# A change to a kernel

A Trainium2 kernel in raw Bass. Each change is traced through the code before it is run; then its result is given, and at the end why.

## The inputs

The reference program's inputs, by name, type and shape:

~~~text
x: float32 [8, 256, 512]
ctx_2048: float32 [8, 256, 512]
L0_attn_Wq: float32 [512, 2048]
L0_attn_Wk: float32 [512, 512]
L0_attn_Wv: float32 [512, 512]
L0_attn_Wo: float32 [2048, 512]
L0_attn_bo: float32 [512]
L0_xattn_ssm_kernel: float32 [32, 512]
L0_xattn_D: float32 [32]
L0_ffn_w_gate_up: float32 [4096, 512]
L0_ffn_w_proj: float32 [512, 2048]
~~~

## The kernel

This version passes the check below. Parts that the changes do not touch are left out, as marked.

~~~python
import itertools
from contextlib import ExitStack
import concourse.bass as bass
import numpy as np
from concourse import mybir
F32 = mybir.dt.float32
# ... lines 7 to 12 stand in the diff
AX_XY = mybir.AxisListType.XY
ABSMAX = bass.bass_isa.ReduceOp.absmax
P = 128
B, S, D = 8, 256, 512
TT = S // P
DB = D // P
NH, NG, DH = 32, 8, 64
REP = NH // NG
KV = NG * DH
HALF = DH // 2
K_UNITS = KV // (2 * P)
UNITS = K_UNITS + NG
LATE = 3
EARLY = UNITS - LATE
KEY_UNITS = {0: 0, 5: 1}
QUERY_UNITS = {n: g for g, n in enumerate(n for n in range(UNITS) if n not in KEY_UNITS)}
UNIT_OF_KEYS = {j: n for n, j in KEY_UNITS.items()}
UNIT_OF_QUERIES = {g: n for n, g in QUERY_UNITS.items()}
CB = NH * DH // P
CAUSAL = S + P
HM, HD = 32, 8
ND = HD // 2
NP = HD * ND + HD // 2
WRAP = HD + ND - 1
LB = D // P
HID = 4 * D
HB = HID // P
GROUP = 64
AHEAD = 4
SHARES = B - 1
WQT = 7
GUT, FIRST_GUT = 5, 2
FIRST_PT, PT_OF_BLOCK = 4, 2
# ... lines 46 to 65 left out
def decoder_layer(nc, x, ctx_pairs, wq, wk, wv, wo, bo, kern, dcoef, w_gu, w_p, rope_cos, rope_sin, key_bias, query_bias,
                  ident, out):
    x2_d = nc.dram_tensor("x2_scratch", (B * S, D), F32).ap()
    halves_d = nc.dram_tensor("unit_halves", (UNITS, 4, HALF, REP, S), F16).ap()
    kpad_d = nc.dram_tensor("kernel_padded", (HM, P + D), F32).ap()
    guq_d = nc.dram_tensor("gate_up_ternary", (2 * HID, D), BF16).ap()
    pq_d = nc.dram_tensor("proj_ternary", (D, HID), BF16).ap()
# ... lines 73 to 81 left out
    with ExitStack() as stack:
        def sem(name):
            return stack.enter_context(nc.semaphore(name))
# ... lines 85 to 90 left out
        ln_mv = sb("ln_mv", [P, TT, 2])
# ... lines 92 to 97 left out
        with ExitStack() as p1:
# ... lines 99 to 102 left out
            xin = sb1("xin", [P, TT, D])
# ... lines 104 to 106 left out
            xres = sb1("xres", [P, TT, D])
# ... lines 108 to 115 left out
            region_o = sb1("region_o", [P, CB * D])
            v_s = sb1("v_s", [P, TT, KV])
            sum_ones = sb1("sum_ones", [P, SQ])
            region_c = sb1("region_c", [P, 3 * REP * CAUSAL + 2 * S])
            bo_s = sb1("bo_s", [P, D])
            rinv = sb1("rinv", [P, S // SQ])
            wmax = sb1("wmax", [P, SCALES])
            wmax_piece = sb1("wmax_piece", [P, O_PIECES // 2])
            wmax_row = sb1("wmax_row", [P, O_PIECES])
            wtop = sb1("wtop", [P, SCALES])
            wpow = sb1("wpow", [P, SCALES])
            winv = sb1("winv", [P, SCALES])
            wscale = sb1("wscale", [P, SCALES])
            cap_scale = sb1("cap_scale", [P, Q_PIECES])
            dist_scale = sb1("dist_scale", [P, Q_PIECES])
            undo_o = sb1("undo_o", [P, 1])
            dcol = sb1("dcol", [HM, 1])
            gthr = sb1("gthr", [P, WQT, 512 // GROUP])
            gscale = sb1("gscale", [P, WQT, 512 // GROUP], BF16)
            key_sum = sb1("key_sum", [P, 2, REP, P])
            w_bf = sb1("w_bf", [P, WQT, 512], BF16)
            wffn = sb1("wffn", [P, WQT, 512])
        with ExitStack() as p2:
            sb2 = sb_in(p2)
            x2r = sb2("x2r", [P, B * TT, D])
            hbuf = sb2("hbuf", [P, 2 * TT, D])
            ln2_var = sb2("ln2_var", [P, B * TT])
            ln2_rstd = sb2("ln2_rstd", [P, B * TT])
            kv = sb2("kv", [P, 2, LB * B, NP])
            cpair = sb2("cpair", [P, AHEAD, LB * B, WRAP])
            toep = sb2("toep", [P, AHEAD, D])
            outT = sb2("outT", [P, LB, B, HM, HD])
            with ExitStack() as p2a:
                sb2a = sb_in(p2a)
                qT = sb2a("qT", [P, LB, B, HM, WRAP])
# ... lines 151 to 158 stand in the diff
                silu = sb3("silu", [P, 2, 2 * S])
                odd_halves = sb3("odd_halves", [P, 2 * DB, S], F16)
                token_halves = sb3("token_halves", [P, TT, 2, D], F16)
                sqsum = sb3("sqsum", [P, 2, 2 * S])
                sumT = sb3("sumT", [P, S])
                mean = sb3("mean", [P, S // SQ])
                rms = sb3("rms", [P, S // SQ])
                rmsT = sb3("rmsT", [P, S])
                ones = sb3("ones", [P, P])
                square = toep[:, 0:2, :]
                pairs = cpair[:].rearrange("p a c n -> p (a c n)").bitcast(F16)
                even_hi, even_lo = [pairs[:, v * DB * S:(v + 1) * DB * S].rearrange("p (k s) -> p k s", k=DB) for v in range(2)]
                even_halves = pairs[:, 0:2 * DB * S].rearrange("p (k s) -> p k s", k=2 * DB)
                h3_halves = (even_halves, odd_halves)
                h3_hi, h3_lo = (even_hi, odd_halves[:, 0:DB]), (even_lo, odd_halves[:, DB:])
                tail_hi, tail_lo = [guT[:, k, :].bitcast(F16).rearrange("p (c s) -> p c s", c=HB) for k in range(2)]
                hn_lo = kv[:].rearrange("p a c n -> p (a c n)").bitcast(F16)[:, 0:HB * S].rearrange("p (c s) -> p c s", c=HB)
        hT_hi, hT_lo = hT_halves[:, 0:DB], hT_halves[:, DB:]
        row_halves = parts[:, RING - 1].rearrange("p a h s -> p (a h s)").bitcast(F16).rearrange("p (i v d) -> p i v d", i=TT, v=2)
        wq_raw = region_o[:].rearrange("p (k n) -> p k n", k=DB)
        wo_parts = region_o[:].bitcast(F16).rearrange("p (c v r n) -> p c v r n", v=2, c=O_PIECES, n=D)
        wo_hi = [wo_parts[:, c, 0] for c in range(O_PIECES)]
        wo_lo = [wo_parts[:, c, 1] for c in range(O_PIECES)]
        wo_slots = region_o[:].rearrange("p (c r n) -> p c r n", c=O_PIECES, n=D)
        wo_raw = ([wo_slots[:, c + O_SHIFT] for c in range(O_PIECES - O_SHIFT)]
                  + [wffn[:, 2 * c + 2:2 * c + 4, :] for c in range(O_SHIFT)])
        wk_raw = region_c[:, 0:DB * KV].rearrange("p (k n) -> p k n", k=DB)
        wv_raw = region_c[:, DB * KV:2 * DB * KV].rearrange("p (k n) -> p k n", k=DB)
        scores_end = 3 * REP * CAUSAL
        sc = region_c[:, 0:scores_end].rearrange("p (n c) -> p n c", n=3)
        rsumT = region_c[:, scores_end + S:]
        sc_first = sc[:, :, 0:REP * S].rearrange("p n (h s) -> p n h s", h=REP)
# ... lines 191 to 194 left out
        kpad = ctx_lo[0:HM, CB // 2:].rearrange("p c s -> p (c s)").bitcast(F32)[:, 0:P + D]
# ... lines 196 to 270 left out
        pv_filled = sem("pv_filled")
        sums_filled = sem("sums_filled")
        rsum_turned = sem("rsum_turned")
        rsum_inverted = sem("rsum_inverted")
        rsum_done = sem("rsum_done")
        ctx_hi_done = sem("ctx_hi_done")
        ctx_lo_done = sem("ctx_lo_done")
        pv_free = sem("pv_free")
        wo_filled = sem("wo_filled")
        wo_undone = sem("wo_undone")
        x2_ready = sem("x2_ready")
        x2_mv_done = sem("x2_mv_done")
        x2_stored = sem("x2_stored")
        w_rounded = sem("w_rounded")
        quant_step = sem("quant_step")
        spread_done = sem("spread_done")
        quant_stored = sem("quant_stored")
        x2r_in = [sem(f"x2r_in{n}") for n in range(2)]
        tern_in = sem("tern_in")
        qT_free = sem("qT_free")
        qT_last_free = sem("qT_last_free")
        h2_done = sem("h2_done")
        t2_filled = sem("t2_filled")
        qT_done = sem("qT_done")
        toep_in = [sem(f"toep_in{p}") for p in range(AHEAD)]
        kv_ready = sem("kv_ready")
        y_filled = sem("y_filled")
        y_first_filled = sem("y_first_filled")
        y_free = sem("y_free")
        halved = sem("halved")
        mix_done = sem("mix_done")
        ones_done = sem("ones_done")
        first_staged = sem("first_staged")
# ... lines 304 to 309 stand in the diff
        h3_hi_done = sem("h3_hi_done")
        h3_lo_done = sem("h3_lo_done")
        h3_in = sem("h3_in")
        up_filled = sem("up_filled")
        silu_done = sem("silu_done")
        hid_done = sem("hid_done")
        square_done = sem("square_done")
        sqsum_done = sem("sqsum_done")
        sqsum_joined = sem("sqsum_joined")
        sum_filled = sem("sum_filled")
        sum_turned = sem("sum_turned")
        rms_turned = sem("rms_turned")
        mean_done = sem("mean_done")
        rms_done = sem("rms_done")
        hn_done = sem("hn_done")
        hn_hi_done = sem("hn_hi_done")
        hn_lo_done = sem("hn_lo_done")
        down_filled = sem("down_filled")
        y_done = sem("y_done")
        out_stored = sem("out_stored")
        N_ROPE = 2
        FIRST_QUANT_STORES, QUANT_STORES = 16 * (1 + FIRST_PT), 16 * (1 + WQT - GUT)
        FIRST_LOADS, LOADS = 16 * (1 + FIRST_PT // PT_OF_BLOCK), 16 * 2
        STEPS = NG + 2
# ... lines 334 to 339 stand in the diff
        PLACED_K, PLACED_Q = 16 * 3, 16 * 2
        QUANT_STEPS = 11
        THRESHOLDS, DIGITS = 4, 8
        TURN = 512
        GU_TURNS = 2 * HID // TURN
        TURNS = GU_TURNS + HID // TURN
        SC_BANKS, PV_BANKS, SUM_BANK, WO_BANKS = (0, 1, 2), (3, 6), 7, (4, 5)
        def unit_bank(n):
            return SC_BANKS[(n + 2) % 3] if n < EARLY else WO_BANKS[(n - EARLY) % 2]
        FIRST_BANKS = (2, 0, 1, 5, 6, 3, 4, 5, 4, 5)
        AHEAD_BANKS = (4, 5, 4)
        def pv_bank(g):
            return PV_BANKS[g % 2]
        STORES = UNITS // 2
        X2_BANKS, X2_EARLY = SC_BANKS, (B - 1) * TT
        X2_LOADS = (range(0, 6), range(6, X2_EARLY))
        X2_BEHIND_OUTPUT = {3: range(0, 3), 5: range(8, 11), 6: range(11, X2_EARLY)}
        X2_BEHIND_VALUES = {6: range(3, 5), 7: range(5, 8)}
        X2_BEHIND_NORMALISE = {4: range(0, 4), 5: range(4, 7), 6: range(7, 9), 7: range(9, X2_EARLY)}
        def x2_bank(n):
            return X2_BANKS[n % 3] if n < X2_EARLY else (PV_BANKS[1], SUM_BANK)[n - X2_EARLY]
        def turned_x2(n):
            heads = slice(n % TT * (HM // TT), (n % TT + 1) * (HM // TT))
            return (bank[:, x2_bank(n), :].rearrange("p (l h r) -> p l h r", l=LB, r=HD), qT[:, :, n // TT, heads, :])
        LAST_X2 = B * TT - 1
        passed = sem("passed")
        def wait_apart(eng, signal, value):
            eng.wait_ge(signal, value)
            eng.sem_inc(passed, 1)
        block = stack.enter_context(nc.Block())
        @block.sync
        def _(sp):
            def load_x(b):
# ... lines 373 to 417 left out
            sp.dma_start(kpad[:, P:P + D], kern).then_inc(kern_in, 16)
# ... lines 419 to 470 left out
            def load_head(h, p):
                src = bass.AP(kpad_d.tensor, h * (P + D) + 1, [[1, P], [1, D]])
# ... lines 473 to 501 left out
                store_x2(b - 1)
                late_units(b)
                store_ffn(b - 1)
                next_share(b)
                next_inputs(b)
            store_x2(B - 3)
            late_units(B - 2)
            store_ffn(B - 3)
            next_share(B - 2)
            next_residual(B - 2, 4 * TT * (B - 2) + 2 * TT)
            turn_rows(B - 1)
            place_early(B - 1)
            store_x2(B - 2)
            place_units(B - 1, range(EARLY, EARLY + 1))
            next_residual(B - 1, 4 * TT * (B - 1) + 2 * TT)
            for n in range(EARLY + 1, UNITS):
                place_units(B - 1, range(n, n + 1))
            def load_x2(n):
                tiles = slice(X2_LOADS[n].start, X2_LOADS[n].stop)
                rows = x2_d[tiles.start * P:tiles.stop * P]
                sp.dma_start(x2r[:, tiles, :], rows.rearrange("(n p) d -> p n d", p=P)).then_inc(x2r_in[n], 16)
            sp.wait_ge(unit_filled, UNITS * B)
            for n in range(2):
                load_x2(n)
            for h in range(AHEAD):
                load_head(h, h)
            store_ffn(SHARES - 1)
            with sp.Fori(0, HM // AHEAD - 1) as n:
                for p in range(AHEAD):
                    sp.wait_ge(y_filled, AHEAD * n + p + 1)
                    load_head(AHEAD * n + p + AHEAD, p)
            def turn_halves(b, p):
                for i in range(TT):
# ... lines 535 to 551 stand in the diff
            for i in range(TT):
                sp.wait_ge(y_done, TT * (B - 1) + i + 1)
                sp.dma_start(out_t[B - 1, :, i, :], x2r[:, TT * (B - 1) + i, :]).then_inc(out_stored, 16)
            sp.wait_ge(out_stored, 16 * (B - 1 + TT))
        @block.tensor
        def _(pe):
            def split_product(dst, pairs, first, last):
                n = len(pairs)
                for k, ((lh, ll), (rh, rl)) in enumerate(pairs):
                    pe.matmul(dst, lh, rh, start=first and k == 0, stop=False)
                    pe.matmul(dst, lh, rl, start=False, stop=False)
                    mm = pe.matmul(dst, ll, rh, start=False, stop=last and k == n - 1)
                return mm
            def turn(b, i, to=0):
                pe.wait_ge(ln_done, TT * b + i + 1)
                for k in range(DB):
                    mm = pe.transpose(bank[:, to + i, k * P:(k + 1) * P], xin[:, i, k * P:(k + 1) * P], ident_s[:])
                mm.then_inc(t_filled, 1)
            def feature_tile(dst, col):
                return split_product(dst, [((w_hi[:, k, col:col + P], w_lo[:, k, col:col + P]), (hT_hi[:, k, :], hT_lo[:, k, :]))
                                           for k in range(DB)], True, True)
            def project(b, n, first=False, to=None, between=None):
                if n == 0 and not first and to is None:
                    pe.wait_ge(hT_in, 16 * TT * (b - 1))
                elif n == 0:
                    pe.wait_ge(hT_lo_done, TT * (b + 1))
                elif to is not None and n == 2:
                    pe.wait_ge(unit_turned, UNITS * b + 1)
                elif first and n in (6, 7):
                    pe.wait_ge(v_ready, n - 5)
                elif first and n >= 8:
                    pe.wait_ge(unit_turned, n - 1)
                elif not first and 3 <= n < EARLY:
# ... lines 585 to 684 left out
            def turn_x2(n):
# ... lines 686 to 688 left out
                for k in range(LB):
# ... lines 690 to 787 left out
            def convolve(h, n):
                pe.wait_ge(kv_ready, h + 1)
                convolve_some(n, slice(0, B), range(LB)).then_inc(y_filled, 1)
# ... lines 791 to 805 left out
            with pe.Fori(1, HM // AHEAD - 1) as q:
# ... lines 807 to 809 left out
            for n in range(AHEAD - 1):
                pe.wait_ge(y_free, HM - AHEAD + n - 1)
                convolve(HM - AHEAD + n, n)
            def turn_out_tile(i, to):
                for k in range(LB):
                    mm = pe.transpose(bank[:, to + i, k * P:(k + 1) * P], stage[:, k, i * P:(i + 1) * P], ident_s[:])
                mm.then_inc(to_filled, 1)
# ... lines 817 to 851 left out
                        for k in range(DB):
                            pe.matmul(dst, guT[:, k, col:col + P], h3_hi[p][:, k, :], start=(k == 0), stop=False)
                            mm = pe.matmul(dst, guT[:, k, col:col + P], h3_lo[p][:, k, :], start=False, stop=(k == DB - 1))
                mm.then_inc(up_filled, 1)
            def sum_squares(b, p, tail=False):
                pe.wait_ge(sqsum_joined, b + 1)
                if not tail:
                    pe.wait_ge(y_done, TT * b)
                pe.matmul(bank[:, 0 if tail else 4, 0:S], ones[:], sqsum[:, p, 0:S], start=True, stop=True).then_inc(sum_filled, 1)
            def down(b, last=False, tail=False):
                hi, lo, to = (tail_hi, tail_lo, 6) if tail else (hn_hi, hn_lo, 4)
                for c in range(HB):
                    if c == TAIL_SUM_AT and last:
                        sum_squares(b + 1, 1, tail=True)
                    if c % 4 == 0:
                        pe.wait_ge(hn_lo_done, 4 * b + c // 4 + 1)
                    for i in range(TT) if not tail or c < TAIL_BOTH else ():
                        pe.matmul(bank[:, to + i, :], hi[:, c, i * P:(i + 1) * P], pT[:, c, :], start=(c == 0), stop=False)
                        mm = pe.matmul(bank[:, to + i, :], lo[:, c, i * P:(i + 1) * P], pT[:, c, :], start=False,
                                       stop=(c == HB - 1))
                        if c == HB - 1:
                            mm.then_inc(down_filled, 1)
                for i in range(TT) if tail else ():
                    for c in range(TAIL_BOTH, HB):
                        pe.matmul(bank[:, to + i, :], hi[:, c, i * P:(i + 1) * P], pT[:, c, :], start=False, stop=False)
                        mm = pe.matmul(bank[:, to + i, :], lo[:, c, i * P:(i + 1) * P], pT[:, c, :], start=False,
                                       stop=(c == HB - 1))
                    mm.then_inc(down_filled, 1)
            def ffn(b, p, first=False, last=False, turned=True):
                for n in range(HB // 2):
                    if first and n == 0:
                        first_up()
                    else:
# ... lines 885 to 891 stand in the diff
                if not first:
                    down(b - 1, last)
            pe.wait_ge(y_free, HM - 2)
            pe.wait_ge(kv_ready, HM)
            convolve_some(AHEAD - 1, slice(0, 1), range(LB)).then_inc(y_first_filled, 1)
            pe.wait_ge(y_free, HM - 1)
            pe.wait_ge(first_staged, 1)
            turn_out_tile(0, FIRST_OUT)
            pe.wait_ge(first_mixed, 2)
            convolve_some(AHEAD - 1, slice(1, B), (3,))
            pe.wait_ge(staged, 1)
            turn_out_tile(1, FIRST_OUT)
            convolve_some(AHEAD - 1, slice(1, B), (2, 1))
            turn_h3_tile(0, 0, FIRST_TURN3)
            convolve_some(AHEAD - 1, slice(1, B), (0,)).then_inc(y_filled, 1)
            turn_h3_tile(0, 1, FIRST_TURN3)
            pe.wait_ge(tern_in, 16 * TURNS)
            ffn(0, 0, first=True, turned=False)
            pe.wait_ge(ones_done, 1)
            ffn(1, 1, turned=False)
            with pe.Fori(1, B // 2 - 1) as i:
                ffn(2 * i, 0)
                ffn(2 * i + 1, 1)
            ffn(B - 2, 0)
            ffn(B - 1, 1, last=True)
            down(B - 1, tail=True)
        @block.scalar
        def _(act):
            def high(b, i, at=0):
                act.wait_ge(t_filled, TT * b + i + 1)
                act.activation(hT_hi[:, :, i * P:(i + 1) * P], bank[:, at + i, :].rearrange("p (k s) -> p k s", k=DB),
                               ACT.Copy, scale=ACT_SCALE).then_inc(hT_hi_done, 1)
            def take_values(b, i):
# ... lines 925 to 930 left out
            def sum_wo_rows(c):
                act.wait_ge(wo_in[c], 16)
                n = WO_BY_ROWS.index(c)
# ... lines 934 to 951 left out
            def high_unit(b, n, first=False):
# ... lines 953 to 955 left out
                act.copy(halves[:, n % 2, 0], parts[:, n % RING, 0]).then_inc(unit_hi_done, 1)
            def round_share(f):
                act.wait_ge(wffn_in, LOADS * f + FIRST_LOADS)
                act.copy(w_bf[:], wffn[:]).then_inc(w_rounded, 1)
            def spread(f, what, dst, step, tiles):
                act.wait_ge(quant_step, QUANT_STEPS * f + step)
                act.copy(dst[:, tiles].rearrange("p t (n c) -> p t n c", c=GROUP),
# ... lines 963 to 997 left out
            def take_x2(n):
                act.wait_ge(t2_filled, n + 1)
                src, dst = turned_x2(n)
                act.copy(dst[:, :, :, 0:HD], src)
                act.copy(dst[:, :, :, HD:WRAP], src[:, :, :, 0:WRAP - HD]).then_inc(qT_free, 1)
# ... lines 1003 to 1074 left out
                        high_unit(1, step - 7)
                    if step == NG + 1:
                        for c in range(O_SHIFT):
                            high_wo(c)
                high_ctx(0, NG - 1, True)
                high_wo(O_SHIFT)
                for n in range(len(AHEAD_BANKS), EARLY):
                    for c in range(2 * n - 3, 2 * n - 1):
                        if c < O_PIECES:
                            high_wo(c)
                    if n == EARLY - 2:
                        for tiles in HALVES:
                            spread(0, gthr, w_cut, THRESHOLDS, tiles)
                    if n == EARLY - 1:
                        act.wait_ge(wo_lo_done, O_PIECES)
                        for tiles in HALVES:
                            spread(0, gscale, w_by, THRESHOLDS, tiles)
                    high_unit(1, n)
            first_batch()
            with act.Fori(1, B - 1) as b:
                attend(b)
            last_batch()
            act.wait_ge(quant_stored, QUANT_STORES * (SHARES - 1) + FIRST_QUANT_STORES)
            for n in range(TURNS):
                act.wait_ge(y_filled, n * (HM // TURNS) + 2)
                if n:
                    act.wait_ge(tern_in, 16 * n)
                if n < GU_TURNS:
                    rows = slice(n * TURN, (n + 1) * TURN)
                    act.dma_start_transpose(guT[:, :, rows], guq_d[rows]).then_inc(tern_in, 16)
                else:
                    cols = slice((n - GU_TURNS) * TURN, (n - GU_TURNS + 1) * TURN)
                    act.dma_start_transpose(pT[:, cols.start // P:cols.stop // P, :], pq_d[:, cols]).then_inc(tern_in, 16)
# ... lines 1108 to 1113 stand in the diff
                    act.activation(h3_hi[p][:, :, i * P:(i + 1) * P], bank[:, at + i, :].rearrange("p (k s) -> p k s", k=DB),
                                   ACT.Copy, scale=ACT_SCALE).then_inc(h3_hi_done, 1)
            def square_of(b, p, n, first):
                act.wait_ge(hid_done, HB // 2 * b + n + 1)
                if n >= 2 or not first:
                    act.wait_ge(sqsum_done, HB // 2 * b + n - 1)
                act.activation(square[:, n % 2], hid[:, p, 2 * n:2 * n + 2, :].rearrange("p a s -> p (a s)"),
                               ACT.Square).then_inc(square_done, 1)
            def high_hidden(b, p, q, hi=hn_hi):
                act.wait_ge(hn_done, 4 * b + q + 1)
# ... lines 1124 to 1131 stand in the diff
                    if first and n == FIRST_OUT_AT - 1:
                        act.wait_ge(mix_done, HM + 1)
                        stage_out(b + 1)
                    if n:
# ... lines 1136 to 1141 stand in the diff
                if not first and not last:
                    for i in range(TT):
                        act.wait_ge(h3_done, TT * (b + 1) + i + 1)
                        act.activation(token_halves[:, i, 0], hbuf[:, i, :], ACT.Copy, scale=ACT_SCALE).then_inc(h3_hi_done, 1)
            def stage_first(i):
                heads = slice(i * (HM // TT), (i + 1) * (HM // TT))
                act.copy(stage.rearrange("p l (h r) -> p l h r", r=HD)[:, :, heads, :],
                         outT[:, :, 0, heads, :]).then_inc((first_staged, staged)[i], 1)
            act.wait_ge(mix_done, HM // TT + 1)
            stage_first(0)
            act.wait_ge(first_mixed, 3)
            stage_first(1)
            high3(0, 0, FIRST_TURN3)
            act.activation(first_silu[:], ident_s[:, 0:1], ACT.Silu)
            act.wait_ge(y_free, HM)
            ffn(0, 0, first=True)
            ffn(1, 1)
            with act.Fori(1, B // 2 - 1) as i:
                ffn(2 * i, 0)
                ffn(2 * i + 1, 1)
            ffn(B - 2, 0)
            ffn(B - 1, 1, last=True)
            for q in range(4):
                high_hidden(B - 1, 1, q, tail_hi)
        @block.vector
        def _(dve):
            def statistics(src, i, n, mv):
                dve.bn_stats(ln_stats[:, i, :], src).then_inc(ln_step, 1)
                wait_apart(dve, ln_step, 2 * n + 1)
                dve.bn_aggr(mv, ln_stats[:, i, :]).then_inc(ln_step, 1)
            def standardise(dst, src, i, n, done):
                dve.wait_ge(rstd_done, n + 1)
                dve.tensor_scalar(dst, src, ln_mv[:, i, 0:1], ln_rstd[:, i:i + 1], ALU.subtract, ALU.mult).then_inc(done, 1)
            def prepare(b, at):
                dve.wait_ge(xin_in, 16 * (b + 1))
                for i in range(TT):
                    statistics(xin[:, i, :], i, at + i, ln_mv[:, i, :])
# ... lines 1179 to 1215 left out
            def output(b, i, dst=None):
# ... lines 1217 to 1219 left out
                scratch = ctx32[:].rearrange("p a h s -> p (a h s)")[:, i * D:(i + 1) * D]
                dve.scalar_tensor_tensor(scratch, bank[:, WO_BANKS[i], :], undo_o[:], bo_s[:], ALU.mult, ALU.add
                                         ).then_inc(wo_undone, 1)
                dve.wait_ge(wo_undone, TT * b + i + 1)
                dve.tensor_tensor(xres[:, i, :] if dst is None else dst, xres[:, i, :], scratch, ALU.add).then_inc(x2_ready, 1)
# ... lines 1225 to 1270 left out
            def largest_of_wo(c):
                n = WO_BY_MAX.index(c)
# ... lines 1273 to 1283 left out
            def statistics_of_x2(i, at):
                statistics(xres[:, i, :], i, at + i, x2_mv[:, i, :])
            def find_thresholds(f):
                base = QUANT_STEPS * f
                dve.wait_ge(w_rounded, f + 1)
                dve.tensor_reduce(gthr[:], w_bf[:].rearrange("p t (n c) -> p t n c", c=GROUP), AX_X, ALU.add,
# ... lines 1290 to 1300 left out
            def find_below(f):
                base = QUANT_STEPS * f + THRESHOLDS
                dve.wait_ge(quant_step, base + 1)
                dve.tensor_tensor(w_cut, w_bf[:], w_cut, ALU.add).then_inc(quant_step, 1)
# ... lines 1305 to 1308 left out
            def scale_digits(f, part):
# ... lines 1310 to 1316 left out
                else:
                    dve.tensor_tensor(w_ternary, w_bf[:], w_by, ALU.add).then_inc(quant_step, 1)
# ... lines 1319 to 1358 left out
            def standardise_x2(n):
# ... lines 1360 to 1368 left out
                dve.tensor_scalar(hbuf[:, n % (2 * TT), :], x2r[:, n, :], ln2_mv[:, n, 0:1], ln2_rstd[:, n:n + 1],
                                  ALU.subtract, ALU.mult).then_inc(h2_done, 1)
            def last_batch():
# ... lines 1372 to 1390 left out
                for i in range(TT):
                    output(b, i, x2r[:, X2_EARLY + i, :])
                for i in range(TT):
                    dve.wait_ge(x2_ready, TT * b + i + 1)
                    n = X2_EARLY + i
                    statistics(x2r[:, n, :], i, (2 * B - 1) * TT + i, ln2_mv[:, n, :])
                for n in range(X2_EARLY, B * TT):
                    standardise_x2(n)
            def first_batch():
# ... lines 1400 to 1432 left out
                dve.tensor_tensor(kpad[:, P:P + 1], kpad[:, P:P + 1], dcol[:], ALU.add).then_inc(kpad_step, 1)
# ... lines 1434 to 1495 left out
            def mix(h, p, first=False):
                dve.wait_ge(y_filled, h + 1)
                mix_behind(h, p, slice(0, LB * B))
                if not first:
                    dve.wait_ge(mix_done, h)
                mix_ahead(h, p, slice(0, LB * B)).then_inc(y_free, 1)
            def views(h, p, b):
                y = bank[:, 4 * p:4 * p + 4, :].rearrange("p l (b x) -> p (l b) x", b=B)
                q = qT[:, :, :, bass.ds(h, 1), :].rearrange("p l b a r -> p (l b) (a r)")
                return y[:, b], q[:, b], prod[:, p, b]
            def windows(v, offset, by):
                return bass.AP(v.tensor, v.offset + offset, [*v.ap[0:-1], *by])
            def mix_behind(h, p, b):
                y, q, slots = views(h, p, b)
                behind = ND * HD
                same = windows(q, 0, [[0, ND - 1], [1, HD]])
                dve.tensor_tensor(windows(slots, behind + 1, [[HD + 1, ND - 1], [1, HD]]), windows(y, HD, [[HD, ND - 1], [1, HD]]),
                                  same, ALU.mult)
                opposite = windows(y, ND * HD, [[1, ND]])
                dve.tensor_tensor(windows(slots, behind, [[HD + 1, ND]]), opposite, windows(q, ND, [[1, ND]]), ALU.mult)
                dve.tensor_tensor(windows(slots, HD * HD - ND, [[1, ND]]), opposite, windows(q, 0, [[1, ND]]), ALU.mult)
            def mix_ahead(h, p, b):
                y, q, slots = views(h, p, b)
                ahead = [[HD, ND], [1, HD]]
                return dve.tensor_tensor(windows(slots, 0, ahead), windows(y, 0, ahead), windows(q, 0, [[1, ND], [1, HD]]), ALU.mult)
            def gather(h, p, b=slice(0, LB * B), terms=ND):
                if terms == ND:
                    dve.wait_ge(halved, h + 1)
                slots = views(h, p, b)[2]
                out = outT[:, :, :, bass.ds(h, 1), :].rearrange("p l b a r -> p (l b) (a r)")[:, b]
                return dve.tensor_reduce(out, windows(slots, 0, [[1, HD], [HD, terms]]), AX_X, ALU.add)
            mix(0, 0, first=True)
            mix(1, 1, first=True)
            gather(0, 0).then_inc(mix_done, 1)
            with dve.Fori(1, HM // 2 - 1) as hp:
                for p in range(2):
                    mix(2 * hp + p, p)
                    gather(2 * hp + p - 1, 1 - p).then_inc(mix_done, 1)
            mix(HM - 2, 0)
            def residual_tile(b, i, at=OUT):
                tok = x2r[:, bass.ds(TT * b + i, 1), :].rearrange("p a d -> p (a d)")
                dve.wait_ge(to_filled, TT * b + i + 1)
                dve.tensor_tensor(tok, bank[:, at + i, :], tok, ALU.add).then_inc(x3_done, 1)
                wait_apart(dve, x3_done, TT * b + i + 1)
                statistics(tok, i, 2 * B * TT + TT * b + i, ln_mv[:, i, :])
# ... lines 1541 to 1546 stand in the diff
                    standardise(hbuf[:, i, :], tok, i, B + 3 + b, h3_done)
            def low3(b, p, at=OUT):
                for i in range(TT):
                    dve.wait_ge(h3_hi_done, TT * b + i + 1)
                    dve.scalar_tensor_tensor(h3_lo[p][:, :, i * P:(i + 1) * P], bank[:, at + i, :].rearrange("p (k s) -> p k s", k=DB),
                                             ACT_SCALE, h3_hi[p][:, :, i * P:(i + 1) * P], ALU.mult, ALU.subtract
                                             ).then_inc(h3_lo_done, 1)
            def gated(b, p, n):
                dve.wait_ge(silu_done, HB // 2 * b + n + 1)
                dve.scalar_tensor_tensor(hid[:, p, 2 * n:2 * n + 2, :].rearrange("p a s -> p (a s)"), bank[:, 2 + n % 2, :],
                                         1.0 / ACT_SCALE, silu[:, n % 2], ALU.mult, ALU.mult).then_inc(hid_done, 1)
            def mean_square(b, at=4):
                dve.wait_ge(sum_filled, b + 1)
                dve.transpose(sumT[:], bank[:, at, 0:S]).then_inc(sum_turned, 1)
                wait_apart(dve, sum_turned, b + 1)
                dve.tensor_scalar(mean[:], sumT[:].rearrange("p (n c) -> p n c", c=SQ)[:, :, 0], 1.0 / (HID * ACT_SCALE ** 2),
                                  RMS_EPS / ACT_SCALE ** 2, ALU.mult, ALU.add).then_inc(mean_done, 1)
            def spread_rms(b):
                wait_apart(dve, rms_done, b + 1)
                dve.transpose(rmsT[:], rms[:].unsqueeze(2).to_broadcast([P, S // SQ, SQ])).then_inc(rms_turned, 1)
            def scaled(b, p, q):
                if q == 0:
                    dve.wait_ge(rms_turned, b + 1)
                    dve.wait_ge(square_done, HB // 2 * (b + 1))
                h = hid[:, p, 4 * q:4 * q + 4, :]
                dve.tensor_tensor(h, h, rmsT[:].unsqueeze(1).to_broadcast([P, 4, S]), ALU.mult).then_inc(hn_done, 1)
            def low_hidden(b, p, q, hi=hn_hi, lo=hn_lo):
                dve.wait_ge(hn_hi_done, 4 * b + q + 1)
                rows = slice(4 * q, 4 * q + 4)
                dve.tensor_tensor(lo[:, rows, :], hid[:, p, rows, :], hi[:, rows, :], ALU.subtract).then_inc(hn_lo_done, 1)
            def finish(b, at=4):
                for i in range(TT):
                    tok = x2r[:, bass.ds(TT * b + i, 1), :].rearrange("p a d -> p (a d)")
                    dve.wait_ge(down_filled, TT * b + i + 1)
                    dve.scalar_tensor_tensor(tok, bank[:, at + i, :], 1.0 / ACT_SCALE, tok, ALU.mult, ALU.add).then_inc(y_done, 1)
            def ffn(b, p, first=False, last=False):
                for n in range(HB // 2):
                    if first and n == FIRST_OUT_AT + 1:
                        residual(b + 1)
                    if first and n == FIRST_OUT_AT + 2:
                        residual_standardised(b + 1)
                    if first and n == FIRST_TURN3_AT + 1:
                        low3(b + 1, 1 - p)
                    if n == 2 and not first:
                        spread_rms(b - 1)
                    if not first and 2 <= n < 6:
                        scaled(b - 1, 1 - p, n - 2)
                    gated(b, p, n)
                    if first and n == 0:
                        gather(HM - 2, 0, others)
                        gather(HM - 1, 1, others).then_inc(mix_done, 2)
                        dve.wait_ge(mix_done, HM + 1)
                        dve.memset(ones[:], 1.0).then_inc(ones_done, 1)
                    if not first and 2 <= n < 6:
                        low_hidden(b - 1, 1 - p, n - 2)
# ... lines 1602 to 1608 stand in the diff
                        dve.wait_ge(h3_hi_done, TT * (b + 1) + i + 1)
                        dve.scalar_tensor_tensor(token_halves[:, i, 1], hbuf[:, i, :], ACT_SCALE, token_halves[:, i, 0],
                                                 ALU.mult, ALU.subtract).then_inc(h3_lo_done, 1)
                if not (first or last):
                    finish(b - 1)
            one, others = slice(0, LB * B, B), slice(1, LB * B)
            gather(HM - 3, 1, one).then_inc(first_mixed, 1)
            dve.wait_ge(y_first_filled, 1)
            mix_behind(HM - 1, 1, one)
            dve.wait_ge(first_mixed, 1)
            mix_ahead(HM - 1, 1, one).then_inc(first_mixed, 1)
            dve.wait_ge(first_mixed, 2)
            gather(HM - 1, 1, one, terms=HD)
            gather(HM - 2, 0, one, terms=HD).then_inc(first_mixed, 1)
            residual_tile(0, 0, FIRST_OUT)
            residual_tile(0, 1, FIRST_OUT)
            for i in range(TT):
                standardise(hbuf[:, i, :], x2r[:, i, :], i, B + 2 + i, h3_done)
            low3(0, 0, FIRST_TURN3)
            gather(HM - 3, 1, others).then_inc(mix_done, 1)
            dve.wait_ge(y_filled, HM)
            mix_behind(HM - 1, 1, others)
            dve.wait_ge(mix_done, HM - 1)
            mix_ahead(HM - 1, 1, others).then_inc(y_free, 1)
            ffn(0, 0, first=True)
            ffn(1, 1)
            with dve.Fori(1, B // 2 - 1) as i:
                ffn(2 * i, 0)
                ffn(2 * i + 1, 1)
            ffn(B - 2, 0)
            ffn(B - 1, 1, last=True)
            mean_square(B - 1, at=0)
            spread_rms(B - 1)
# ... lines 1642 to 1648 left out
        def _(pool):
            def deviation(n, steps=None, mv=ln_mv, var=ln_var, rstd=ln_rstd, tiles=slice(0, TT)):
                wait_apart(pool, ln_step, 2 * TT * (n + 1) if steps is None else steps)
                v, r = var[:, tiles], rstd[:, tiles]
                pool.tensor_scalar(v, mv[:, tiles, 1], LN_EPS, None, ALU.add).then_inc(var_done, 1)
# ... lines 1654 to 1659 left out
            def add_parts(b, n):
                slot = parts[:, n % RING]
                pool.wait_ge(unit_turned, UNITS * b + n + 1)
                pool.tensor_tensor(slot[:, 0], slot[:, 0], slot[:, 1], ALU.add).then_inc(unit_summed, 1)
            def mask(b, g):
                wait_apart(pool, exp_done, NG * b + g + 1)
                for s in (sc_first[:, g % 3, :, 0:P], sc_second[:, g % 3]):
                    last = pool.affine_select(s, s, pattern=[[0, REP], [1, P]],
                                              compare_op=ALU.is_ge, fill=0.0, base=0, channel_multiplier=-1)
                last.then_inc(masked, 1)
            def add_keys(b, g):
# ... lines 1671 to 1674 left out
                pool.tensor_tensor(key_sum[:, g % 2], sc_first[:, g % 3, :, P:S], sc_second[:, g % 3], ALU.add).then_inc(keys_added, 1)
# ... lines 1676 to 1679 left out
            def keep_x2(b, steps):
                wait_apart(pool, ln_step, steps)
                pool.tensor_copy(ln2_mv[:, bass.ds(TT * b, TT), :], x2_mv[:]).then_inc(x2_mv_done, 1)
# ... lines 1683 to 1699 left out
            def products(n):
                p = n % 2
                c = cpair[:, n]
                ahead = bass.AP(c.tensor, c.offset, [c.ap[0], [WRAP, LB * B], [1, ND], [1, HD]])
                here = c[:, :, 0:HD].unsqueeze(2).to_broadcast([P, LB * B, ND, HD])
# ... lines 1705 to 1769 left out
            def halve(h, p):
                pool.wait_ge(y_free, h + 1)
                slots = prod[:, p]
                pool.tensor_tensor(slots[:, :, 0:ND * HD], slots[:, :, 0:ND * HD], slots[:, :, ND * HD:], ALU.add
# ... lines 1774 to 1780 left out
            with pool.Fori(1, HM // AHEAD) as q:
# ... lines 1782 to 1787 left out
            halve(HM - 2, 0)
            def accumulate(b, p, n):
# ... lines 1790 to 1792 left out
                else:
                    pool.wait_ge(sqsum_done, HB // 2 * b + n)
                    pool.tensor_tensor(sqsum[:, p], sqsum[:, p], square[:, n % 2], ALU.add).then_inc(sqsum_done, 1)
                if n == HB // 2 - 1:
                    pool.wait_ge(sqsum_done, HB // 2 * (b + 1))
                    pool.tensor_tensor(sqsum[:, p, 0:S], sqsum[:, p, 0:S], sqsum[:, p, S:], ALU.add).then_inc(sqsum_joined, 1)
# ... lines 1799 to 1801 left out
            def ffn(b, p, first=False, last=False):
                for n in range(HB // 2):
                    if n == (FIRST_OUT_AT + 1 if first else HB // 2 - 1) and not last:
# ... lines 1805 to 1810 left out
            halve(HM - 1, 1)
            pool.wait_ge(mix_done, HM + 1)
# ... lines 1813 to 1818 left out
            ffn(B - 1, 1, last=True)
# ... lines 1820 to 1835 left out
    return cos, sin, key_bias, query_bias, np.eye(P, dtype=np.float32)
def kernel(x, ctx_2048, L0_attn_Wq, L0_attn_Wk, L0_attn_Wv, L0_attn_Wo, L0_attn_bo, L0_xattn_ssm_kernel, L0_xattn_D,
# ... lines 1838 to 1840 left out
    def by_units(w):
        return np.asarray(w).reshape(D, -1, REP, HALF, 2).transpose(0, 1, 4, 3, 2).reshape(D, -1)
    def by_halves(w):
        return np.asarray(w).reshape(NG, REP, 2, SQ, D).transpose(0, 2, 1, 3, 4).reshape(NH * DH, D)
    c = np.asarray(ctx_2048).reshape(B, HM, HD, LB, P).transpose(1, 4, 3, 0, 2)[:, ::-1]
    c = np.concatenate([c, c[..., 0:WRAP - HD]], axis=-1).reshape(HM, P, LB * B, WRAP)
# ... lines 1847 to 1855 left out
    out = nc.dram_tensor("out", (B, S, D), F32, kind="ExternalOutput").ap()
# ... lines 1857 to 1859 left out
~~~

## The check

Each version is built for the chip and then run in the instruction-level simulator with its race detector on. The run must end, and the outputs must be finite and agree with the reference within bounds. A version can fail by a data race, a semaphore race, a deadlock, NaN or inf, wrong values, a read of memory that it has not written, or a refusal by the build. The simulator fills memory that was never written with NaN and refuses most reads of bytes that still belong to an earlier tile.

## Change 1, to the kernel above

~~~diff
--- before.py
+++ after.py
@@ -7,6 +7,7 @@
 F16 = mybir.dt.float16
 BF16 = mybir.dt.bfloat16
 I32 = mybir.dt.int32
+U16 = mybir.dt.uint16
 ALU = mybir.AluOpType
 ACT = mybir.ActivationFunctionType
 AX_X = mybir.AxisListType.X
@@ -151,8 +152,12 @@
                 prod = sb2a("prod", [P, 2, LB * B, HD * HD])
                 guT = sb2a("guT", [P, DB, 2 * HID], BF16)
                 pT = sb2a("pT", [P, HB, D], BF16)
+                out_planes = sb2a("out_planes", [P, TT, 2, LB, P], U16)
+                token_planes = sb2a("token_planes", [P, TT, 2, D], U16)
+                out_rows = sb2a("out_rows", [P, TT, D])
             with ExitStack() as p3:
                 sb3 = sb_in(p3)
+                outT16 = outT[:].bitcast(U16)
                 stage = hbuf[:, TT:, :].rearrange("p a d -> p (a d)").rearrange("p (l s) -> p l s", l=LB)
                 hid = sb3("hid", [P, 2, HB, S])
                 hn_hi = sb3("hn_hi", [P, HB, S], F16)
@@ -304,6 +309,9 @@
         first_mixed = sem("first_mixed")
         staged = sem("staged")
         to_filled = sem("to_filled")
+        planes_done = sem("planes_done")
+        planes_in = sem("planes_in")
+        rows_done = sem("rows_done")
         x3_done = sem("x3_done")
         h3_done = sem("h3_done")
         t3_filled = sem("t3_filled")
@@ -334,6 +342,7 @@
         WO_AFTER = 5
         WO_SEEN = 4
         OUT_AT = HB // 2 - 3
+        ROWS_AT = (3, 4)
         FIRST_OUT_AT, FIRST_TURN3_AT = 3, 6
         FIRST_OUT, FIRST_TURN3, OUT = 0, 2, 6
         TAIL_SUM_AT, TAIL_BOTH = 5, 3 * HB // 4
@@ -535,17 +544,26 @@
                     wait_apart(sp, h3_lo_done, TT * b + i + 1)
                     sp.dma_start_transpose(h3_halves[p][:, :, i * P:(i + 1) * P],
                                            token_halves[:, i].rearrange("p v d -> p (v d)")).then_inc(h3_in, 16)
+            def turn_planes(b):
+                for i in range(TT):
+                    wait_apart(sp, planes_done, TT * (b - 2) + i + 1)
+                    sp.dma_start_transpose(token_planes[:, i].rearrange("p v (l d) -> p (v l) d", d=P),
+                                           out_planes[:, i].rearrange("p v l s -> p (v l s)")).then_inc(planes_in, 16)
             def store_rows(b):
                 sp.wait_ge(y_done, TT * (b + 1))
                 sp.dma_start(out_t[b], x2r[:, bass.ds(TT * b, TT), :]).then_inc(out_stored, 16)
             sp.wait_ge(tern_in, 16 * TURNS)
+            turn_planes(2)
             turn_halves(2, 0)
             store_rows(0)
             with sp.Fori(1, B // 2 - 1) as i:
+                turn_planes(2 * i + 1)
                 turn_halves(2 * i + 1, 1)
                 store_rows(2 * i - 1)
+                turn_planes(2 * i + 2)
                 turn_halves(2 * i + 2, 0)
                 store_rows(2 * i)
+            turn_planes(B - 1)
             turn_halves(B - 1, 1)
             store_rows(B - 3)
             store_rows(B - 2)
@@ -885,7 +903,7 @@
                         up(b, p, n, not first or n >= 2, turned)
                     if n == 1 and not first:
                         sum_squares(b - 1, 1 - p)
-                    if n == (FIRST_OUT_AT if first else OUT_AT) and not last:
+                    if first and n == FIRST_OUT_AT:
                         turn_out(b + 1)
                     if first and n == FIRST_TURN3_AT:
                         turn_h3(b + 1)
@@ -1108,6 +1126,15 @@
             def stage_out(b):
                 act.copy(stage.rearrange("p l (h r) -> p l h r", r=HD),
                          outT[:, :, bass.ds(b, 1), :, :].rearrange("p l a h r -> p l (a h) r")).then_inc(staged, 1)
+            def split_out(b):
+                for i in range(TT):
+                    tokens = outT16[:, :, bass.ds(b, 1), i * (HM // TT):(i + 1) * (HM // TT)]
+                    act.copy(out_planes[:, i].rearrange("p v l s -> p l s v"),
+                             tokens.rearrange("p l a h (r v) -> p l (a h r) v", v=2)).then_inc(planes_done, 1)
+            def join_rows(b, i):
+                act.wait_ge(planes_in, 16 * (TT * (b - 2) + i + 1))
+                act.wait_ge(x3_done, TT * (b - 1) + i + 1)
+                act.copy(out_rows[:, i].bitcast(U16).rearrange("p (d v) -> p v d", v=2), token_planes[:, i]).then_inc(rows_done, 1)
             def high3(b, p, at=OUT):
                 for i in range(TT):
                     act.wait_ge(t3_filled, TT * b + i + 1)
@@ -1124,8 +1151,7 @@
                 act.copy(hi[:, 4 * q:4 * q + 4, :], hid[:, p, 4 * q:4 * q + 4, :]).then_inc(hn_hi_done, 1)
             def ffn(b, p, first=False, last=False):
                 if not (first or last):
-                    act.wait_ge(to_filled, TT * (b + 1))
-                    stage_out(b + 1)
+                    split_out(b + 1)
                 for n in range(HB // 2):
                     act.wait_ge(up_filled, HB // 2 * b + n + 1)
                     act.activation(silu[:, n % 2], bank[:, n % 2, :], ACT.Silu, scale=1.0 / ACT_SCALE).then_inc(silu_done, 1)
@@ -1136,6 +1162,8 @@
                         square_of(b, p, n - 1, first)
                     if not first and 2 <= n < 6:
                         high_hidden(b - 1, 1 - p, n - 2)
+                    if n in ROWS_AT and not (first or last):
+                        join_rows(b + 1, ROWS_AT.index(n))
                     if first and n == FIRST_TURN3_AT:
                         high3(b + 1, 1 - p)
                 square_of(b, p, HB // 2 - 1, first)
@@ -1541,6 +1569,13 @@
             def residual(b):
                 for i in range(TT):
                     residual_tile(b, i)
+            def residual_of_rows(b):
+                for i in range(TT):
+                    tok = x2r[:, bass.ds(TT * b + i, 1), :].rearrange("p a d -> p (a d)")
+                    dve.wait_ge(rows_done, TT * (b - 2) + i + 1)
+                    dve.tensor_tensor(tok, out_rows[:, i], tok, ALU.add).then_inc(x3_done, 1)
+                    wait_apart(dve, x3_done, TT * b + i + 1)
+                    statistics(tok, i, 2 * B * TT + TT * b + i, ln_mv[:, i, :])
             def residual_standardised(b):
                 for i in range(TT):
                     tok = x2r[:, bass.ds(TT * b + i, 1), :].rearrange("p a d -> p (a d)")
@@ -1602,7 +1637,7 @@
                     if n == 1 and not first:
                         mean_square(b - 1)
                     if n == OUT_AT + 1 and not (first or last):
-                        residual(b + 1)
+                        residual_of_rows(b + 1)
                 if not first and not last:
                     residual_standardised(b + 1)
                     for i in range(TT):
~~~

### Trace

1. The diff in order:
 - `U16` is a new dtype name.
 - `out_planes`, `token_planes` and `out_rows` join `p2a` behind `pT`. `outT16` is a view of `outT`.
 - There are three new semaphores: `planes_done`, `planes_in`, `rows_done`. `ROWS_AT = (3, 4)` is new.
 - SP gains `turn_planes(b)`: two DMA transposes per batch, called for batches 2 to 7.
 - PE's `turn_out(b + 1)` now runs only in the first `ffn`.
 - ACT gains `split_out` and `join_rows`. It loses the `to_filled` wait and `stage_out` for middle batches.
 - DVE replaces `residual(b + 1)` by `residual_of_rows(b + 1)`.

2. Layout of the planes. `split_out` sends `outT16[:, :, b, 16 heads, 16 u16]`, seen as `p l (a h r) v`, into `out_planes[:, i]`, seen as `p l s v`. Both are [128, 4, 128, 2]. ACT computes in fp32, so 16-bit integers survive exactly. The transpose takes [128, 1024] to [128, 8, 128], the shape `turn_halves` already uses. Its result is `token_planes[s, v, l*128+p]`. `join_rows` writes u16 at `2d+v` of `out_rows`, rebuilding the fp32 word at `d = l*128+p`. The old `turn_out_tile` gave the same column order. Tile i holds heads 16i to 16i+15, which is 128 tokens. The values are right.

3. Transpose legality. The type has 2 bytes, the issuer is SP, the destination is SBUF, and there are 128 partitions. The Trainium skill's DMA page allows this from HWDGE and warns against two transposing streams at once. ACT's transposes all finish before SP passes `sp.wait_ge(tern_in, 16 * TURNS)`, so only the SP stream remains.

4. Counts. The first `split_out(2)`, in ffn(1), brings `planes_done` to 2, and SP waits for 1 and 2. For b=4 SP waits for 5 and 6. For b=7 it waits for 11 and 12, which ffn(6) supplies. `join_rows(2, 0)` waits for `planes_in` 16 and `x3_done` 3, which is batch 1's tile 0. DVE waits for `rows_done` 1 and 2 at n = OUT_AT+1 = 6, after ACT's n = 3 and 4. For b=7 that is 11 and 12. All targets are reachable.

5. Does SP reach `turn_planes` in time? Before `turn_planes(3)` stands `store_rows(0)`, which needs `y_done` 2 from `finish(0)` at the end of ffn(1). `split_out(3)` belongs to ffn(2). Before `turn_planes(7)` stands `store_rows(4)`, served at the end of ffn(5). No cycle appears.

6. Reuse of the new buffers. `split_out(b+1)` follows `join_rows(b, 1)` on ACT, which waited for the full `planes_in` count of both tiles, so `out_planes` has been read. The next transpose waits for `planes_done`. Between the join and that split ACT waits for `h3_done`, which DVE raises only after consuming `rows_done`, so `token_planes` is free. `out_rows[:, i]` is protected by `x3_done >= TT*(b-1)+i+1`, raised by the DVE add that read the previous rows. `outT` is complete because ACT waited for `mix_done` HM+1 in ffn(0). The removed `to_filled` wait guarded only `stage`, now unused after batch 1.

7. Can `join_rows(b, 0)` pass early? `turn_planes` starts tile 1 without waiting for tile 0's completion. Both add 16 to `planes_in`. ACT's first wait for b=2 is `>= 16` while up to 32 can arrive. The DMA page states that two DMAs in flight sharing one semaphore can let engine completions of the second fill the first's count. Nothing printed orders tile 1's increments behind that wait: SP waits only for `planes_done` 2, and ACT raises both increments before it reaches n = 3. This is a possible semaphore race, with stale `token_planes` behind it. The passing transposes on `tern_in` are issued one at a time, so they do not show this form safe.

8. Do the allocations fit? Bytes per partition in `p2`:
 - `x2r` 16*512*4 = 32768
 - `hbuf` 8192
 - `ln2_var` and `ln2_rstd` 128
 - `kv` 2*32*36*4 = 9216
 - `cpair` 4*32*11*4 = 5632
 - `toep` 8192
 - `outT` 4*8*32*8*4 = 32768

 These sum to 96896. In `p2a`: `qT` 4*8*32*11*4 = 45056, `prod` 16384, `guT` 32768, `pT` 16384, together 110592. Before the change the two groups make 207488.

9. The new tensors are `out_planes` 2*2*4*128*2 = 4096, `token_planes` 2*2*512*2 = 4096 and `out_rows` 2*512*4 = 4096, so 12288 more. The sum is 219776, before `ln_mv` and the other outer tensors. The Trainium skill's SBUF page gives 224 KiB active and about 208 KiB usable after the descriptor scratch, which is 212992. The old sum left 5504 bytes for the outer tensors; the new sum is 6784 over.

10. Could the dtypes or nesting lower this sum? `kv` and `cpair` are bitcast to F16 at lengths needing fp32 storage, and `outT16` splits each word in two, so the default is fp32. `p2a` nests inside `p2`, so the groups add. `p3` comes after `p2a` closes and takes 32768+8192+4*4096+1024+32+32+1024+512 = 59968. That stays below the 61440 of `qT` and `prod`, so it clears `guT` but lends nothing to the new tensors. The lines creating `nc` are left out. A build without the 16 KiB scratch (229376 bytes) would hold the sum.

11. Weighing. Shapes, counts and buffer reuse close. Two faults stand: the SBUF total exceeds the usable size, and the shared `planes_in` allows an early join. The first would stop the build on every schedule, ahead of any run. The second would be met next if the builder grants the whole 224 KiB. The forecast is a refusal for space.

Verdict before the run: the build refuses it (chance of passing: 24 in 100).

### Result

The version failed with a semaphore race.

~~~text
SemaphoreRace: Activation (I-5937) waits for semaphore $213 planes_in >= 16, which can be met by SP (I-627) (incremented it to 16) and also by SP (I-630) (incremented it to 32): on hardware the wait may pass after either.
~~~

## Trying a fix

Step 7 found this fault. The two SP instructions, I-627 and I-630, are the tile 0 and tile 1 transposes of `turn_planes(2)`; Activation I-5937 is `join_rows(2, 0)` waiting for 16. Each tile needs a count of its own, which keeps both transposes in flight.

~~~diff
--- before.py
+++ after.py
@@ -311,5 +311,5 @@
         to_filled = sem("to_filled")
         planes_done = sem("planes_done")
-        planes_in = sem("planes_in")
+        planes_in = [sem(f"planes_in{i}") for i in range(TT)]
         rows_done = sem("rows_done")
         x3_done = sem("x3_done")
@@ -549,5 +549,5 @@
                     wait_apart(sp, planes_done, TT * (b - 2) + i + 1)
                     sp.dma_start_transpose(token_planes[:, i].rearrange("p v (l d) -> p (v l) d", d=P),
-                                           out_planes[:, i].rearrange("p v l s -> p (v l s)")).then_inc(planes_in, 16)
+                                           out_planes[:, i].rearrange("p v l s -> p (v l s)")).then_inc(planes_in[i], 16)
             def store_rows(b):
                 sp.wait_ge(y_done, TT * (b + 1))
@@ -1133,5 +1133,5 @@
                              tokens.rearrange("p l a h (r v) -> p l (a h r) v", v=2)).then_inc(planes_done, 1)
             def join_rows(b, i):
-                act.wait_ge(planes_in, 16 * (TT * (b - 2) + i + 1))
+                act.wait_ge(planes_in[i], 16 * (b - 1))
                 act.wait_ge(x3_done, TT * (b - 1) + i + 1)
                 act.copy(out_rows[:, i].bitcast(U16).rearrange("p (d v) -> p v d", v=2), token_planes[:, i]).then_inc(rows_done, 1)
~~~

Each tile's semaphore gains 16 per batch, so `join_rows(b, i)` waits for 16 * (b - 1): 16 for batch 2, 96 for batch 7. The next increment of the same semaphore follows `planes_done` from `split_out(b + 1)`, which ACT issues after both joins, so it is ordered behind the wait. One more semaphore is taken and no SBUF. The remaining risk is a second fault behind this one, such as an ordering that the removed `turn_out` supplied in left-out lines. Chance of passing: 79 in 100.

The patched version passed the check.

The run confirms that a semaphore per tile removes the race, with the allocations left as they were; the patched version was not run on a chip. The patch cures the fault and gives up no overlap: both transposes may still be in flight, and each join waits only for its own tile. It takes one more semaphore. `turn_halves` likewise puts both tiles on `h3_in`, but the waits for it are left out, so no mend is shown to be needed there.

## Why change 1 failed

The rule comes from the message and, for the chip, from the DMA page of the Trainium skill: a DMA's 16 increments come from engines that finish independently, so a wait for one DMA's count is unsafe when a second DMA adds to the same semaphore and its increments are ordered neither after that wait nor after the first DMA's. Before the change no DMA stood in this path: PE's in-order transposes raised `to_filled`.

A chip could be harmed: a count made of both DMAs' increments lets `join_rows` read stale parts of `token_planes[:, 0]`.

The trace in hindsight. Step 7 reached the real cause. The error was in the ranking of step 11, "The first would stop the build on every schedule", resting on step 9's "the new sum is 6784 over".

Steps 8 to 10 recount correctly: 207488 before, 219776 after. But the build accepted those allocations, and the patched version, which leaves them alone, passed. The 208 KiB limit was therefore not the one this build applied; step 10 itself noted that a build without the scratch would hold the sum. The kernel issues its printed DMAs from SP and ACT, and the DMA page ties the descriptor rings to SWDGE, which should have lowered confidence in the 16 KiB deduction. The builder's limit is not printed.

Step 7 also called the race only "possible". For the checker it was decided by the printed lines: ACT raises both `planes_done` counts before its wait, so the second DMA's increments are ordered neither after that wait nor after the first DMA's.

To carry over. When two DMAs that may be in flight together increment one semaphore, check that each wait asks for their combined total, or that each DMA has a semaphore of its own, and rank a lower wait on a shared one as a definite fault where the increments it leaves out are ordered neither after the wait nor after the increments it counts. A space refusal that rests on an unprinted builder limit should rank below it.
